# A change to a kernel

A Trainium2 kernel in raw Bass. Each change is traced through the code before it is run; then its result is given, and at the end why.

## The inputs

From the reference program:

~~~python
kernel_name = 'mk_seq_postln_d2_jaxref_r8_ff1b58'
~~~

The reference program's inputs, by name, type and shape:

~~~text
L0_attn_x: float32 [2, 512, 512]
L0_attn_wq: float32 [512, 4096]
L0_attn_wk: float32 [512, 1024]
L0_attn_wv: float32 [512, 1024]
L0_attn_wo: float32 [4096, 512]
L0_ffn_w1: float32 [1792, 512]
L0_ffn_mean_w1: float32 [1792, 512]
L0_ffn_w2: float32 [512, 1792]
L0_ffn_mean_w2: float32 [512, 1792]
L0_ffn_w3: float32 [1792, 512]
L0_ffn_mean_w3: float32 [1792, 512]
L1_attn_Wq: float32 [512, 512]
L1_attn_Wk: float32 [128, 512]
L1_attn_Wv: float32 [128, 512]
L1_attn_Wo: float32 [512, 512]
L1_ffn_Wg: float32 [1376, 512]
L1_ffn_Wu: float32 [1376, 512]
L1_ffn_Wd: float32 [512, 1376]
L1_ffn_ag: float32 [1376]
L1_ffn_au: float32 [1376]
L1_ffn_ad: float32 [512]
~~~

## The kernel

This version passes the check below. Parts that the changes do not touch are left out, as marked.

~~~python
import math
from contextlib import ExitStack
import numpy as np
import concourse.bass as bass
from concourse import mybir
F32 = mybir.dt.float32
F32R = mybir.dt.float32r
ALU = mybir.AluOpType
ACT = mybir.ActivationFunctionType
AX = mybir.AxisListType
P = 128
D = 512
DC = D // P
BATCH, SEQ = 2, 512
TOK = BATCH * SEQ
TT = TOK // P
QT = SEQ // P
# ... lines 18 to 21 left out
KVH1, G1, HD1 = 8, 4, 16
SCALE1 = 0.25
TOPK = 128
RESOLVED = P * 16
WINDOW = 15
SIDE = (WINDOW + 1) // 2
# ... lines 28 to 34 stand in the diff
NT0 = INT0 // P
NT1 = -(-INT1 // P)
FCOLS = 3 * D
MCH = 448
# ... lines 39 to 43 left out
def build_kernel(nc, x, attn0_w, ffn0_w, mean_w, attn1_w, ffn1_w, ad_rows, quant, consts, rope0, rope1, out):
    ctx = ExitStack()
    with ctx:
        def sem(name):
            return ctx.enter_context(nc.semaphore(name))
        with nc.sbuf_tensor("XT", [P, 8192], F32R) as XT:
            pass
        XT1 = ctx.enter_context(nc.sbuf_tensor("XT1", [P, 4096], F32R))
        SG = ctx.enter_context(nc.sbuf_tensor("SG", [P, 4096], mybir.dt.bfloat16))
        XT2 = ctx.enter_context(nc.sbuf_tensor("XT2", [P, 2048], F32R))
        AF = ctx.enter_context(nc.sbuf_tensor("AF", [P, 19300], F32))
        with nc.sbuf_tensor("AR", [P, 25600], F32R) as AR:
            pass
        AR1 = ctx.enter_context(nc.sbuf_tensor("AR1", [P, 10240], F32R))
        BF = ctx.enter_context(nc.sbuf_tensor("BF", [P, 15360], F32))
        PS = ctx.enter_context(nc.psum_tensor("PS", [P, 8, 512], F32))
        scr = nc.dram_tensor("rope_scratch", (BATCH, 5, 2, P, SEQ), F32, kind="Internal").ap()
        def f32(view):
            return view.bitcast(F32)
        y = AF[:, 0:4096].rearrange("p (t d) -> p t d", t=TT)
        ident = AF[:, 4096:4224]
        sums = AF[:, 4228:4231]
# ... lines 66 to 69 left out
        var = AF[:, 4308:4316]
# ... lines 71 to 98 left out
        xT = XT[:, 0:8192].rearrange("p (s c k) -> p s c k", s=2, c=DC)
# ... lines 100 to 111 left out
        W1 = {"q": AR1[:, 0:4096].rearrange("p (s h c k) -> p s h c k", s=2, h=4, c=DC),
# ... lines 113 to 117 left out
        above = SG[:, 0:1536].rearrange("p (r k) -> p r k", r=3)
        less_big = SG[:, 1536:2048]
        ident_b, big_b, negbig_b = SG[:, 2048:2176], SG[:, 2176:2304], SG[:, 2304:2432]
        kst = AR1[:, 0:4096].rearrange("p (h k) -> p h k", h=KVH1)
        OT1 = AR1[:, 4096:5120].rearrange("p (s h k) -> p s h k", s=2, h=4)
        ident_r, mask_r = AR1[:, 5120:5248], AR1[:, 5248:5376]
        S1 = [AF[:, base:base + 8192].rearrange("p (h k) -> p h k", h=16),
              BF[:, 0:8192].rearrange("p (h k) -> p h k", h=16)]
        rq = BF[:, 0:2048].bitcast(F32R).rearrange("p (r s k) -> p r s k", r=2, s=2)
        Vz = BF[:, 8192:12800].rearrange("p (j k) -> p j k", j=QT)
        work = BF[:, 12800:13312]
        o = base + 8192
        P1 = AF[:, o:o + 4096].rearrange("p (r h k) -> p r h k", r=2, h=4)
        PT1 = AF[:, o + 4096:o + 5120].rearrange("p (r k) -> p r k", r=2)
# ... lines 132 to 139 stand in the diff
        o += 48
        st["thr"] = small[:, o:o + 16]
        o += 16
# ... lines 143 to 154 stand in the diff
        junk = [AF[:, base + 14336:base + 14592].bitcast(mybir.dt.bfloat16), BF[:, 13312:13568].bitcast(mybir.dt.bfloat16)]
        rsum1, rinv1 = AF[:, 4528:4544], AF[:, 4544:4560]
        s_const = sem("s_const")
        s_ready = sem("s_ready")
        s_x = sem("s_x")
        s_out = sem("s_out")
        def wait(eng, s, v):
            if isinstance(v, int) and v <= 0:
                return
            eng.wait_ge(s, v)
        def mm3(dst, lhs, rhs, n, flags=True, more=False, first=True):
            k = 0
            last = None
            for c in range(n):
                for a, m in SPLIT_PASSES:
                    last = nc.tensor.matmul(dst, lhs(a, c), rhs(m, c), start=(first and k == 0),
                                            stop=(k == 3 * n - 1 and not more))
                    k += 1
            return last
        def names(tag, *ns):
            return {n: sem(f"{tag}_{n}") for n in ns}
        def turn_pe(pe, k):
            for t in range(TT):
                pe.wait_ge(T["fed"], TT * k + t + 1)
                wait(pe, T["low"], TT * k + t - 1 if t >= 2 else TT * k)
                for c in range(DC):
                    last = nc.tensor.transpose(PS[:, t % 2, c * P:(c + 1) * P], y[:, t, c * P:(c + 1) * P], ident)
# ... lines 182 to 202 left out
            nc.vector.tensor_scalar(var, mv[:, :, 1], EPS, None, ALU.add).then_inc(N["var"], 1)
# ... lines 204 to 207 left out
            nc.vector.tensor_tensor(nwt, rstd, rstd, ALU.mult).then_inc(N["var"], 1)
            dve.wait_ge(N["var"], v + 3)
            nc.vector.tensor_tensor(nwt, nwt, var, ALU.mult).then_inc(N["var"], 1)
            dve.wait_ge(N["var"], v + 4)
            nc.vector.tensor_scalar(nwt, nwt, -0.5, 1.5, ALU.mult, ALU.add).then_inc(N["var"], 1)
            dve.wait_ge(N["var"], v + 5)
            nc.vector.tensor_tensor(rstd, rstd, nwt, ALU.mult).then_inc(N["var"], 1)
# ... lines 215 to 226 left out
        N = names("norm", "stats", "aggr", "var", "sqrt")
# ... lines 228 to 467 left out
                nc.gpsimd.tensor_tensor(qs[:, slot, :], qs[:, slot, :], stab, ALU.mult).then_inc(R0["sin"], 1)
# ... lines 469 to 515 left out
        def dve_attn0(dve):
# ... lines 517 to 536 left out
                nc.vector.tensor_tensor(y[:, t, :], PS[:, 5, :], y[:, t, :], ALU.add).then_inc(A0["yadd"], 1)
# ... lines 538 to 557 left out
            def body(g, first, last_group):
                for u in range(NU):
# ... lines 560 to 569 left out
                    src = PS[:, 0:2, :].rearrange("p a (h k) -> p (a h) k", h=2)[:, :, k0 * P:256]
# ... lines 571 to 611 left out
        def sp_attn0(sp):
# ... lines 613 to 618 left out
            def weights(g):
                wait(sp, A0["wq_lo"], 4 * g)
                wait(sp, A0["wk_lo"], g)
                wait(sp, A0["wv_lo"], g)
# ... lines 623 to 628 left out
            def body(g, first, last_group):
                mean(g, 0)
                mean(g, 1)
                if not last_group:
                    weights(g + 1)
                for s in range(2, 6):
# ... lines 635 to 642 stand in the diff
            body(1, 1, False)
            body(2, 0, False)
            pairs = (nt - 1) // 2
            with eng.Fori(1, pairs) as p:
# ... lines 647 to 650 left out
        def sp_ffn(sp, F, nt, wdram, diff, before):
            def load(j, s, first):
                if not first:
                    if diff:
                        wait(sp, F["w2_lo"], j - 1)
                    else:
                        wait(sp, F["h_lo"], 2 * (j - 1))
# ... lines 658 to 669 left out
        def pool_ffn(pool, F, nt, diff):
# ... lines 671 to 682 left out
            def w13_lo(j, s):
# ... lines 684 to 687 left out
            def w2_lo(j, s):
# ... lines 689 to 691 left out
            def h_lo(j, s, b):
# ... lines 693 to 716 left out
        def ffn_combine(dve, F, j, s):
            dve.wait_ge(F["sign"], j + 1)
            for m in range(3):
                sl = slice(512 * m, 512 * (m + 1))
                last = nc.vector.scalar_tensor_tensor(raww[:, s, 0, sl], raww[:, s, 0, sl], coeff[:, m:m + 1],
                                                      raww[:, s, 1, sl], ALU.mult, ALU.add)
            last.then_inc(F["w"], 1)
        def act_ffn(act, F, nt, diff):
# ... lines 725 to 729 left out
            def w2_hi(j, s):
                wait(act, F["down"], TT * (j - 1))
                nc.scalar.activation(W2[:, s, 0], raww[:, s, 0, 1024:1536], ACT.Copy).then_inc(F["w2_hi"], 1)
            def silu(j, b, tile_scale):
                act.wait_ge(F["gate"], 2 * j + b + 1)
                wait(act, F["h"], 2 * (j - 1) + b + 1)
                nc.scalar.activation(sg[:, b], PS[:, 2 * b, :], ACT.Silu, scale=tile_scale).then_inc(F["silu"], 1)
            def h_hi(j, s, b):
# ... lines 738 to 755 left out
        def dve_ffn(dve, F, nt, diff, k):
# ... lines 757 to 768 left out
            def yadd(j, t):
                dve.wait_ge(F["down"], TT * j + t + 1)
                nc.vector.tensor_tensor(y[:, t, :], PS[:, 4 + t % 4, :], y[:, t, :], ALU.add).then_inc(F["yadd"], 1)
# ... lines 772 to 786 left out
        def pe_ffn(pe, F, nt):
            def gate(j, s, b):
                pe.wait_ge(F["w13_lo"], j + 1)
                wait(pe, F["h"], 2 * (j - 1) + b + 1)
                for m in range(2):
                    last = mm3(PS[:, 2 * b + m, :], lambda a, c: W13[:, s, a, m, c, :],
                               lambda q, c: xT[:, q, c, b * SEQ:(b + 1) * SEQ], DC)
                last.then_inc(F["gate"], 1)
            def down(j, s):
                pe.wait_ge(F["w2_lo"], j + 1)
                pe.wait_ge(F["h_lo"], 2 * j + 2)
                for t in range(TT):
                    wait(pe, F["yadd"], TT * j + t - 3)
                    mm3(PS[:, 4 + t % 4, :], lambda a, c: hT[:, s, a, t * P:(t + 1) * P],
                        lambda q, c: W2[:, s, q, :], 1).then_inc(F["down"], 1)
            def body(j, s, first):
                gate(j, s, 0)
                gate(j, s, 1)
                if not first:
                    down(j - 1, 1 - s)
# ... lines 807 to 818 stand in the diff
            n = x // 2
            i = TILES1[n] % QT if x < NB else 0
# ... lines 821 to 828 stand in the diff
            return 16 * min(x + 2, NB) + 32 * before(x) + 2 * h + side
        def keys_read(x, h=15):
            return (listed(x, h, 1) if tile_of(x)[1] > 0 else scored(x, h)) + 1
        def tcount(x, q, kb):
            return sum(4 * (tile_of(v)[1] + 1) for v in range(x)) + q * (tile_of(x)[1] + 1) + kb
        def sp_attn1(sp):
            assert NT0 % 2 == 0 and WO0 == 2 * FCOLS
            sp.wait_ge(F0["w2_lo"], NT0 - 1)
            sp.dma_start(raw[:, 0:WO0], attn1_w[:, 0:WO0]).then_inc(A1["raw_qkv"], 16)
            sp.wait_ge(F0["yadd"], TT * NT0)
# ... lines 839 to 850 stand in the diff
            sp.wait_ge(A1["v"], TT)
            for s in range(2):
                sp.wait_ge(A1[f"stored{s}"], 16 * NI)
            for x in range(NB):
                n, i, hf, W = tile_of(x)
                b = n // QT
                if x >= 3:
                    sp.wait_ge(A1["ring_full"], keys_read(x - 3))
                for low in (0, 64):
                    for j in range(2):
                        for a, s in enumerate((0, 0, 1)):
                            src = scr[b, 2 * hf + j, s].rearrange("(c h) t -> c h t", c=HD1)
                            sp.dma_start(f32(qst[x % 3][low + a * HD1:low + (a + 1) * HD1, 8 * j:8 * j + 8]),
                                         src[:, :, i * P:(i + 1) * P]).then_inc(A1[f"qst{x % 3}"], 16)
                if n % QT == 0:
# ... lines 866 to 879 stand in the diff
                    pe.wait_ge(A1["wk_lo"], 1)
                wait(pe, R1["cos"], r - 1)
                w = W1["q"][:, :, j] if j < 4 else W1["k"]
# ... lines 883 to 901 stand in the diff
                    two = (2 * pair, 2 * pair + 1)
                    for h in two:
                        nc.tensor.matmul(slot(scored(x, h))[:, 0:W], qst[x % 3][0:48, h, :],
                                         kst[0:48, 4 * hf + h // G1, 0:W], start=True, stop=False)
                    for h in two:
                        nc.tensor.matmul(slot(scored(x, h))[:, W - P:W], ident_r, mask_r, start=False, stop=True)\
                            .then_inc(A1["ring_full"], 1)
            def lists(x, h):
                n, i, hf, W = tile_of(x)
                q, k = qst[x % 3][:, h, :], kst[:, 4 * hf + h // G1, 0:W]
                mark = above[:, h % 3, 0:W]
                if h % 8 == 0:
                    pe.wait_ge(A1["kneg"], 2 * (n // QT) + hf + 1)
                over = slot(listed(x, h, 1))
                nc.tensor.matmul(over[:, 0:W], ident_b, less_big[:, 0:W], start=True, stop=False)
                pe.wait_ge(A1["above"], 16 * before(x) + h + 1)
# ... lines 918 to 921 left out
                nc.tensor.matmul(under[:, 0:W], q[0:48], k[0:48], start=False, stop=True).then_inc(A1["ring_full"], 1)
                nc.tensor.matmul(over[:, 0:W], q[64:112], k[64:112], start=False, stop=True).then_inc(A1["ring_full"], 1)
            def values(x, q):
                n, i, hf, W = tile_of(x)
                pe.wait_ge(A1["pnorm"], 4 * x + q + 1)
                for kb in range(i + 1):
                    tn = tcount(x, q, kb)
                    wait(pe, A1["pt"], tn - 1)
                    for h in range(G1):
                        last = nc.tensor.transpose(PS[:, 4 + tn % 2, h * P:(h + 1) * P],
# ... lines 932 to 936 left out
            def product(x, q, kb):
                n, i, hf, W = tile_of(x)
# ... lines 939 to 971 left out
        def act_weights1(act):
            act.wait_ge(F0["gate"], 2 * NT0)
            for h in range(4):
                split_hi(act, A1, "q", 0, h)
            act.wait_ge(F0["down"], TT * NT0)
            for k in ("k", "v"):
                split_hi(act, A1, k, 0)
        def act_attn1(act):
            split_hi(act, A1, "o", 0)
            def swap(r):
                src = PS[:, 6 + r % 2, :]
                act.wait_ge(R1["proj"], r + 1)
                wait(act, R1["rot"], r - 1)
                nc.scalar.activation(qs[0:64, r % 2, :], src[64:128, :], ACT.Copy)
                nc.scalar.activation(qs[64:128, r % 2, :], src[0:64, :], ACT.Copy).then_inc(R1["swap"], 1)
            swap(0)
            for r in range(NI):
                if r + 1 < NI:
# ... lines 990 to 1017 stand in the diff
                act.wait_ge(A1["nmax"], x + 1)
                un = 4 * x + q
                if un >= 2:
                    xx, qq = (x, q - 2) if q >= 2 else (x - 1, q + 2)
                    act.wait_ge(A1["turned"], tcount(xx, qq, tile_of(xx)[1]) + 1)
                for h in range(G1):
                    hd = 4 * q + h
                    kw = {} if i > 0 else {"accum_out": rsum1[:, hd:hd + 1]}
                    last = nc.scalar.activation(P1[:, q % 2, h, 0:W], S1[x % 2][:, hd, 0:W], ACT.Exp,
                                                bias=st["nmax"][:, x % 2, hd:hd + 1], scale=SCALE1, **kw)
                last.then_inc(A1["exp"], 1)
            def pt(x, q):
                for kb in range(tile_of(x)[1] + 1):
# ... lines 1031 to 1033 left out
                    nc.scalar.activation(PT1[:, tn % 2, :], PS[:, 4 + tn % 2, :], ACT.Copy).then_inc(A1["pt"], 1)
            for x in range(0, NB + 2):
# ... lines 1036 to 1053 left out
                if shown:
                    act.wait_ge(A1["tau"], xp + 1)
# ... lines 1056 to 1060 left out
                    pt(xp, 3)
        def pool_attn1(pool):
            for h in range(4):
                split_lo(pool, A1, "q", 0, h)
# ... lines 1065 to 1073 stand in the diff
                sl = P1[:, q % 2, :, 0:W]
                nc.gpsimd.tensor_tensor(sl, sl, rinv1[:, 4 * q:4 * q + 4].unsqueeze(2).to_broadcast([P, G1, W]),
                                        ALU.mult).then_inc(A1["pnorm"], 1)
# ... lines 1077 to 1083 stand in the diff
            negate(0, 1)
            for x in range(NB):
                for q in range(4):
                    norm(x, q)
                if x in (2 * QT - 2, 2 * QT - 1):
                    pool.wait_ge(A1["pnorm"], 4 * x + 4)
                    negate(1, x % 2)
# ... lines 1091 to 1101 stand in the diff
                dve.wait_ge(R1["cos"], r + 1)
                wait(dve, R1["hi"], r)
                wait(dve, R1["lo"], r)
                v.tensor_tensor(rot, tcos, qs[:, r % 2, :], ALU.add).then_inc(R1["rot"], 1)
                if r + 1 < NI:
                    cos(r + 1)
# ... lines 1108 to 1116 stand in the diff
            v.memset(gap, 1.0).then_inc(A1["tiny"], 1)
            tiny = [2]
            def step(ins):
                ins.then_inc(A1["tiny"], 1)
                tiny[0] += 1
                dve.wait_ge(A1["tiny"], tiny[0])
            def evac(x, q):
                n, i, hf, W = tile_of(x)
                if x >= 2:
                    dve.wait_ge(A1["exp"], 4 * (x - 2) + q + 1)
                    if tile_of(x - 2)[1] > 0:
                        dve.wait_ge(A1["final"], 4 * before(x - 2) + q + 1)
                for h in range(4 * q, 4 * q + 4):
                    k = scored(x, h)
# ... lines 1131 to 1175 stand in the diff
                    step(v.tensor_tensor(st["scaled"], st["scaled"], st["square"], ALU.mult))
                    step(v.tensor_scalar(st["err"], a, aim, None, ALU.subtract))
                    step(v.tensor_tensor(st["step"], st["scaled"], st["err"], ALU.mult))
                    step(v.tensor_tensor(st["err"], st["err"], st["err"], ALU.mult))
# ... lines 1180 to 1192 stand in the diff
                W = tile_of(x)[3]
                for side in range(2):
                    k = listed(x, h, side)
                    dve.wait_ge(A1["ring_full"], k + 1)
                    v.max(best[:, h, SIDE * side:SIDE * side + SIDE], PS[:, k % 4, 0:W]).then_inc(A1["ring_free"], 1)
            def cut(x):
                n, i, hf, W = tile_of(x)
                missing, below, over = st["square"], st["err"], st["scaled"]
                rows = missing.unsqueeze(2).to_broadcast([P, 16, 16])
                dve.wait_ge(A1["above"], 16 * (before(x) + 1))
                step(v.tensor_scalar(missing, acc[:, 2], -1.0, float(TOPK), ALU.mult, ALU.add))
                step(v.tensor_tensor(hit, at_tau.unsqueeze(1).to_broadcast([P, 16, 16]), rows, ALU.is_equal))
                dve.wait_ge(A1["ring_free"], listed(x, 15, 1) + 1)
# ... lines 1206 to 1208 left out
                step(v.tensor_tensor(st["tau"][:, x % 2], below, over, ALU.subtract))
# ... lines 1210 to 1212 left out
                v.tensor_reduce(flag_row, val.rearrange("p h s -> p (h s)"), AX.X, ALU.add).then_inc(A1["cut"], 1)
            def resolve(x):
                n, i, hf, W = tile_of(x)
# ... lines 1216 to 1235 left out
                v.tensor_copy(flag_row, flag_row).then_inc(A1["tau"], 1)
            def final(x, q):
                n, i, hf, W = tile_of(x)
                dve.wait_ge(A1["exp"], 4 * x + q + 1)
                if i > 0:
                    for h in range(4 * q, 4 * q + 4):
                        pr = P1[:, q % 2, h % 4, 0:W]
                        last = v.scalar_tensor_tensor(pr, S1[x % 2][:, h, 0:W], st["tau"][:, x % 2, h:h + 1], pr,
# ... lines 1244 to 1247 left out
            for x in range(-1, NB + 2):
# ... lines 1249 to 1255 left out
                for h in range(16):
# ... lines 1257 to 1266 left out
                    if done >= 0 and h == 15:
                        dve.wait_ge(A1["yproj"], done + 1)
                        t = TILES1[done]
                        v.tensor_tensor(y[:, t, :], PS[:, 7, :], y[:, t, :], ALU.add).then_inc(A1["yadd"], 1)
# ... lines 1271 to 1273 left out
                if 0 <= xp < NB and xp % (2 * QT) == 0:
# ... lines 1275 to 1277 left out
                    dve.wait_ge(A1["tiny"], 1)
                    dst = Vz.rearrange("p j (v c) -> p j v c", c=P + HD1)[:, :, :, 0:HD1]
                    src = Vc[:, b * QT:(b + 1) * QT, :].rearrange("p j (v c) -> p j v c", c=HD1)
                    v.tensor_copy(dst, src).then_inc(A1["vz"], 1)
                if topk:
                    resolve(xp)
                elif 0 <= xp < NB:
                    v.memset(st["tau"][:, xp % 2], 0.0).then_inc(A1["tau"], 1)
                for q in range(4):
                    if 0 <= xp < NB:
                        final(xp, q)
                    if x + 1 < NB:
# ... lines 1290 to 1295 stand in the diff
        block = ctx.enter_context(nc.Block())
        @block.sync
        def _(sp):
            for t in range(TT):
                sp.dma_start(y[:, t, :], x[t * P:(t + 1) * P, :]).then_inc(s_x, 16)
            sp.dma_start(ident, consts[:, 0:128]).then_inc(s_const, 16)
            sp.dma_start(mask0, consts[:, 128:384]).then_inc(s_const, 16)
            sp.dma_start(AF[:, base + WCOLS:base + WCOLS + 1024], rope0).then_inc(s_const, 16)
            sp_attn0(sp)
            def free0(sp, slot):
# ... lines 1306 to 1309 left out
                else:
                    sp.wait_ge(A0["mean_abs"], 6 * KVH0)
                    sp.wait_ge(A0["yadd"], NU * KVH0)
# ... lines 1313 to 1355 left out
        def _(pool):
# ... lines 1357 to 1359 left out
            pool.wait_ge(F1["ad"], 16)
            pool_ffn(pool, F1, NT1, False)
        @block.vector
        def _(dve):
            nc.vector.memset(ones, 1.0).then_inc(s_ready, 1)
            for t in range(TT):
                dve.wait_ge(s_x, 16 * TT)
# ... lines 1367 to 1375 left out
            dve_ffn(dve, F0, NT0, True, 2)
            norm_dve(dve, 2)
            dve_attn1(dve)
            norm_dve(dve, 3)
# ... lines 1380 to 1385 stand in the diff
    neg = np.float32(NEG)
    prev = np.where(i[None, :] > i[:, None], np.float32(0), neg)
# ... lines 1388 to 1394 stand in the diff
        return np.concatenate([np.cos(ang), np.sin(ang) * sign], axis=1).astype(np.float32)
    half0 = HD0 // 2
    f0 = (np.float32(10000.0) ** (-np.arange(half0, dtype=np.float32) / np.float32(half0))).astype(np.float32)
    f1 = (np.float32(1.0) / np.float32(10000.0) ** (np.arange(0, HD1, 2, dtype=np.float32) / np.float32(HD1)))
# ... lines 1399 to 1401 left out
def _normal_quantile(p):
    lo, hi = -8.0, 8.0
    for _ in range(60):
        mid = 0.5 * (lo + hi)
        lo, hi = (mid, hi) if 0.5 * (1.0 + math.erf(mid / math.sqrt(2.0))) < p else (lo, mid)
    return 0.5 * (lo + hi)
def _quantiles():
    q = np.arange(P)[:, None] + P * np.arange(1, QT)[None, :] + 1.0
    z = np.vectorize(_normal_quantile)(1.0 - AIM / q)
    slope = 0.25 * np.sqrt(2 * np.pi) * np.exp(z * z / 2) / q
    j = np.arange(SIDE)
# ... lines 1413 to 1419 stand in the diff
def _layout(i):
    wq, wk, wv = (_chunks(np.asarray(i[k])) for k in ("L0_attn_wq", "L0_attn_wk", "L0_attn_wv"))
    wo = np.asarray(i["L0_attn_wo"]).reshape(KVH0, G0, P, D).transpose(0, 2, 1, 3).reshape(KVH0, P, G0 * D)
    wq = wq.reshape(KVH0, G0, P, DC * P).transpose(0, 2, 1, 3).reshape(KVH0, P, G0 * DC * P)
# ... lines 1424 to 1429 left out
        return np.concatenate([g, u, w2.T.reshape(nt, P, D)], axis=2)
# ... lines 1431 to 1448 left out
    consts, rope0, rope1 = _constants()
# ... lines 1450 to 1464 left out
~~~

## The check

Each version is built for the chip and then run in the instruction-level simulator with its race detector on. The run must end, and the outputs must be finite and agree with the reference within bounds. A version can fail by a data race, a semaphore race, a deadlock, NaN or inf, wrong values, a read of memory that it has not written, or a refusal by the build. The simulator fills memory that was never written with NaN and refuses most reads of bytes that still belong to an earlier tile.

## Change 1, to the kernel above

~~~diff
--- before.py
+++ after.py
@@ -28,7 +28,7 @@
 AIM = TOPK
 BIG = 2.0 ** 126
 NONE = 99.0
-ROUNDS = 4
+UPDATES = 3
 PRIOR = 100.0
 ACC_OF = (0, 1, 0, 2)
 INT0, INT1 = 1792, 1376
@@ -132,8 +132,25 @@
         Vc = AF[:, o + 5120:o + 6144].rearrange("p (t k) -> p t k", t=TT)
         assert o + 6144 <= 19300
         bigs = AF[:, base + WCOLS + 1280:base + WCOLS + 1920]
+        picks = AF[:, 15104:15752]
+        same_head = picks[:, 512:640]
+        def half(view):
+            return view.bitcast(mybir.dt.bfloat16)
+        rotb = half(BF[:, 2048:4608]).rearrange("p (r k) -> p r k", r=5 * BATCH)
+        wide = half(BF[:, 4608:5376]).rearrange("p (j k) -> p j k", j=QT - 1)
+        gram = half(BF[:, 5376:6912]).rearrange("p (b j i k) -> p b j i k", b=BATCH, j=4, i=QT - 1)
+        ksum = half(BF[:, 6912:7008]).rearrange("p (b j i h) -> p b j i h", b=BATCH, j=4, i=QT - 1)
+        quad = half(BF[:, 7008:7392]).rearrange("p (r i k) -> p r i k", r=2, i=QT - 1)
+        spread_of = half(BF[:, 7392:7648])
+        one_head = half(BF[:, 7648:7652])
+        one_col = half(BF[:, 7652:7653])[:, 0:1]
+        mean0, msq0, var0, two_sd = (BF[:, 12800 + 192 * k:12992 + 192 * k].rearrange("p (i h) -> p i h", i=QT - 1)
+                                     for k in (0, 1, 2, 3))
+        first_thr, first_slope = (SG[:, 2560 + 384 * k:2944 + 384 * k].bitcast(F32).rearrange("p (i h) -> p i h", i=QT - 1)
+                                  for k in (0, 1))
+        SUMS = PS[:, 4, P:512].rearrange("p (s i b j h) -> p s i b j h", s=2, i=QT - 1, b=BATCH, j=4)
         small = BF[:, 13824:15360]
-        names16 = ("nslope", "step", "drop", "scaled", "square", "err", "spread", "msum", "mdiff", "vsum")
+        names16 = ("step", "drop", "scaled", "square", "err")
         st = {n: small[:, 16 * k:16 * k + 16] for k, n in enumerate(names16)}
         o = 16 * len(names16)
         acc = small[:, o:o + 48].rearrange("p (r h) -> p r h", r=3)
@@ -143,12 +160,12 @@
         for n in ("nthr", "rmax", "nmax", "tau"):
             st[n] = small[:, o:o + 32].rearrange("p (r h) -> p r h", r=2)
             o += 32
-        stat6 = small[:, o:o + 96].rearrange("p (h s) -> p h s", h=16)
-        ztab = small[:, o + 96:o + 102]
-        at_tau, at_gap = small[:, o + 102:o + 118], small[:, o + 118:o + 134]
-        flag_row = small[:, o + 134:o + 135]
-        flag_int = small[0:1, o + 135:o + 136].bitcast(mybir.dt.int32)
-        o += 136
+        inv_n = small[:, o:o + 3]
+        ztab = small[:, o + 4:o + 10]
+        at_tau, at_gap = small[:, o + 10:o + 26], small[:, o + 26:o + 42]
+        flag_row = small[:, o + 42:o + 43]
+        flag_int = small[0:1, o + 43:o + 44].bitcast(mybir.dt.int32)
+        o += 44
         best, hit, val, gap = (small[:, o + 256 * k:o + 256 * k + 256].rearrange("p (h s) -> p h s", h=16) for k in range(4))
         o += 1024
         assert o <= 1536
@@ -635,8 +652,9 @@
                     mean(g, s)
             groups(sp, body)
         def ffn_sems(tag):
-            return names(tag, "raw0", "raw1", "d", "sign", "w", "w13_hi", "w13_lo", "w2_hi", "w2_lo", "gate", "silu", "h",
-                         "h_hi", "h_lo", "down", "yadd", "ad")
+            own = ("d", "sign", "w") if tag == "f0" else ("ad", "w")
+            return names(tag, *own, "raw0", "raw1", "w13_hi", "w13_lo", "w2_hi", "w2_lo", "gate", "silu", "h",
+                         "h_hi", "h_lo", "down", "yadd")
         F0, F1 = ffn_sems("f0"), ffn_sems("f1")
         def tiles(eng, nt, body):
             body(0, 0, True)
@@ -807,12 +825,23 @@
             tiles(pe, nt, body)
             down(nt - 1, (nt - 1) % 2)
         A1 = names("a1", "raw_qkv", "raw_wo", "wq_hi", "wq_lo", "wk_hi", "wk_lo", "wv_hi", "wv_lo", "wo_hi", "wo_lo",
-                   "tables", "vproj", "v", "vz", "stored0", "stored1", "kst00", "kst01", "kst02", "kst03",
-                   "kst10", "kst11", "kst12", "kst13", "qst0", "qst1", "qst2", "mask", "mask_r",
-                   "ring_full", "ring_free", "kneg", "above", "tiny", "stat", "nmax", "thr", "acc", "cut", "tau",
+                   "tables", "vproj", "v", "vz", "stored0", "stored1", "kst0", "kst1", "kst2", "kst3", "qst0", "qst1", "qst2", "mask", "mask_r",
+                   "ring_full", "ring_free", "kneg", "above", "tiny", "nmax", "thr", "acc", "cut", "tau",
                    "flag_ps", "exp", "final", "rinv", "pnorm", "turned", "pt", "pv", "o_hi", "o_lo", "yproj", "yadd")
         R1 = names("r1", "proj", "swap", "cos", "sin", "rot", "hi", "lo")
+        B1 = names("b1", "picks", "rotb", "wide_ps", "wide", "gram_ps", "gram", "turn_ps", "quad", "sums_ps",
+                   "var", "two_sd", "first")
         NI = 5 * BATCH
+        def chunk(r):
+            return r // 5, (r + 4) % 5
+        def wait_first(eng, x):
+            eng.wait_ge(B1["first"], 1)
+        def first_of(table, x):
+            n, i, hf, W = tile_of(x)
+            c = 32 * (n // QT) + 16 * hf
+            return table[:, i - 1, c:c + 16]
+        def blocks():
+            return [(i, j) for i in range(1, QT) for j in range(i)]
         NB = 2 * TT
         TILES1 = [0, 1, 2, 3, 5, 6, 7, 4]
         def tile_of(x):
@@ -821,8 +850,6 @@
             return n, i, x % 2, (i + 1) * P
         def before(x):
             return sum(1 for v in range(x) if tile_of(v)[1] > 0)
-        def stat_keys(i):
-            return P * min(i, 2)
         def scored(x, h):
             return 16 * x + 32 * before(x - 1) + h
         def listed(x, h, side):
@@ -839,12 +866,14 @@
             sp.dma_start(raw[:, WO0:WCOLS], attn1_w[:, WO0:WCOLS]).then_inc(A1["raw_wo"], 16)
             sp.dma_start(AF[:, rope1_at:rope1_at + 1024], rope1).then_inc(A1["tables"], 16)
             sp.dma_start(ztab, quant[:, 0:6]).then_inc(A1["mask"], 16)
+            sp.dma_start(inv_n, quant[:, 40:43]).then_inc(A1["mask"], 16)
+            sp.dma_start(picks, consts[:, 1536:2184]).then_inc(A1["mask"], 16)
             sp.dma_start(at_tau, quant[:, 8:24]).then_inc(A1["mask"], 16)
             sp.dma_start(at_gap, quant[:, 24:40]).then_inc(A1["mask"], 16)
             sp.dma_start(bigs, consts[:, 896:1536]).then_inc(A1["mask"], 16)
             sp.dma_start(mask0[:, 0:P], consts[:, 768:896]).then_inc(A1["mask"], 16)
             for r in range(NI):
-                b, j = r // 5, r % 5
+                b, j = chunk(r)
                 sp.wait_ge(R1["lo"], r + 1)
                 for s in range(2):
                     sp.dma_start(scr[b, j, s], f32(rq[:, r % 2, s, :])).then_inc(A1[f"stored{r % 2}"], 16)
@@ -866,14 +895,63 @@
                     for g in range(4):
                         if x >= 2:
                             sp.wait_ge(A1["ring_full"], keys_read(x - 2, G1 * g + G1 - 1))
+                        elif x == 1:
+                            sp.wait_ge(A1["ring_full"], scored(0, G1 * g + G1 - 1) + 1)
                         for low in (0, 64):
                             for a, s in enumerate((0, 1, 0)):
                                 src = scr[b, 4, s].rearrange("(c h) t -> c h t", c=HD1)
                                 sp.dma_start(f32(kst[low + a * HD1:low + (a + 1) * HD1, 4 * hf + g]),
-                                             src[:, 4 * hf + g]).then_inc(A1[f"kst{hf}{g}"], 16)
+                                             src[:, 4 * hf + g]).then_inc(A1[f"kst{g}"], 16)
         def pe_attn1(pe):
+            def keys_wide(b):
+                pe.wait_ge(B1["picks"], 3)
+                pe.wait_ge(B1["rotb"], 5 * b + 1)
+                wait(pe, B1["gram"], 4 * b)
+                for j in range(QT - 1):
+                    nc.tensor.matmul(PS[:, j, :], rotb[:, 5 * b, j * P:(j + 1) * P], spread_of, start=True, stop=True)\
+                        .then_inc(B1["wide_ps"], 1)
+            def keys_gram(b):
+                pe.wait_ge(B1["wide"], 3 * b + 3)
+                for g in range(4):
+                    if g == 3:
+                        wait(pe, B1["quad"], 4 * b)
+                    for i, j in blocks():
+                        lhs = wide[:, j, g * P:(g + 1) * P]
+                        nc.tensor.matmul(PS[:, g, (i - 1) * P:i * P], lhs, lhs, start=j == 0, stop=j == i - 1)
+                    for i, j in blocks():
+                        last = nc.tensor.matmul(PS[:, g, 3 * P + i:3 * P + i + 1], wide[:, j, g * P:(g + 1) * P],
+                                                one_col, start=j == 0, stop=j == i - 1)
+                    last.then_inc(B1["gram_ps"], 1)
+            def turned_queries(r):
+                b, g = chunk(r)
+                k = 4 * b + g
+                pe.wait_ge(B1["rotb"], r + 1)
+                pe.wait_ge(B1["gram"], 4 * b + 4)
+                wait(pe, B1["quad"], k)
+                for i in range(1, QT):
+                    last = nc.tensor.matmul(PS[:, 3, (i - 1) * P:i * P], gram[:, b, g, i - 1],
+                                            rotb[:, r, i * P:(i + 1) * P], start=True, stop=True)
+                last.then_inc(B1["turn_ps"], 1)
+            def moment_sums(r):
+                b, g = chunk(r)
+                k = 4 * b + g
+                pe.wait_ge(B1["quad"], k + 1)
+                for i in range(1, QT):
+                    nc.tensor.matmul(SUMS[:, 0, i - 1, b, g], quad[:, k % 2, i - 1], one_head, start=True, stop=True)
+                    last = nc.tensor.matmul(SUMS[:, 1, i - 1, b, g], rotb[:, r, i * P:(i + 1) * P],
+                                            ksum[:, b, g, i - 1], start=True, stop=True)
+                last.then_inc(B1["sums_ps"], 1)
+            def moments(r):
+                if r >= 3 and (r - 3) % 5 == 0 and r - 3 < NI:
+                    keys_wide((r - 3) // 5)
+                if r >= 5 and (r - 5) % 5 == 0 and r - 5 < NI:
+                    keys_gram((r - 5) // 5)
+                if 0 <= r - 5 < NI and (r - 5) % 5:
+                    turned_queries(r - 5)
+                if 0 <= r - 6 < NI and (r - 6) % 5:
+                    moment_sums(r - 6)
             for r in range(NI):
-                b, j = r // 5, r % 5
+                b, j = chunk(r)
                 if j < 4:
                     pe.wait_ge(A1["wq_lo"], j + 1)
                 else:
@@ -883,19 +961,21 @@
                 mm3(PS[:, 6 + r % 2, :], lambda a, c: w[:, a, c, :], lambda m, c: xT[:, m, c, b * SEQ:(b + 1) * SEQ],
                     DC).then_inc(R1["proj"], 1)
                 t = r - 2
-                if t < 0:
-                    continue
-                pe.wait_ge(A1["wv_lo"], 1)
-                wait(pe, A1["v"], t - 1)
-                mm3(PS[:, 4 + t % 2, 0:P], lambda a, c: xT[:, a, c, t * P:(t + 1) * P],
-                    lambda m, c: W1["v"][:, m, c, :], DC).then_inc(A1["vproj"], 1)
+                if t >= 0:
+                    pe.wait_ge(A1["wv_lo"], 1)
+                    wait(pe, A1["v"], t - 1)
+                    mm3(PS[:, 4 + t % 2, 0:P], lambda a, c: xT[:, a, c, t * P:(t + 1) * P],
+                        lambda m, c: W1["v"][:, m, c, :], DC).then_inc(A1["vproj"], 1)
+                moments(r)
+            for r in range(NI, NI + 7):
+                moments(r)
             pe.wait_ge(A1["mask_r"], 6)
             def slot(k):
                 wait(pe, A1["ring_free"], k - 3)
                 return PS[:, k % 4]
             def scores(x, q):
                 n, i, hf, W = tile_of(x)
-                pe.wait_ge(A1[f"kst{hf}{q}"], 96 * (n // QT + 1))
+                pe.wait_ge(A1[f"kst{q}"], 96 * (2 * (n // QT) + hf + 1))
                 if q == 0:
                     pe.wait_ge(A1[f"qst{x % 3}"], 16 * 12 * (x // 3 + 1))
                 for pair in range(2 * q, 2 * q + 2):
@@ -990,28 +1070,42 @@
                     swap(r + 1)
                 act.wait_ge(R1["rot"], r + 1)
                 wait(act, A1[f"stored{r % 2}"], 32 * (r // 2))
+                wait(act, B1["rotb"], r - 1)
                 nc.scalar.activation(rq[:, r % 2, 0, :], rot, ACT.Copy).then_inc(R1["hi"], 1)
+                if r % 5 == 2:
+                    b = r // 5
+                    wait(act, B1["gram_ps"], 4 * b)
+                    for j in range(QT - 1):
+                        act.wait_ge(B1["wide_ps"], 3 * b + j + 1)
+                        nc.scalar.activation(wide[:, j, :], PS[:, j, :], ACT.Copy).then_inc(B1["wide"], 1)
                 t = r - 2
                 if t < 0:
                     continue
                 act.wait_ge(A1["vproj"], t + 1)
                 nc.scalar.activation(Vc[:, t, :], PS[:, 4 + t % 2, 0:P], ACT.Copy).then_inc(A1["v"], 1)
             act.wait_ge(A1["vproj"], TT)
-            act.wait_ge(A1["mask"], 80)
+            act.wait_ge(A1["mask"], 112)
             nc.scalar.activation(ident_r, ident, ACT.Copy).then_inc(A1["mask_r"], 1)
             nc.scalar.activation(mask_r, mask0[:, 0:P], ACT.Copy).then_inc(A1["mask_r"], 1)
             nc.scalar.activation(ident_b, ident, ACT.Copy).then_inc(A1["mask_r"], 1)
             nc.scalar.activation(less_big, bigs[:, 0:SEQ], ACT.Copy).then_inc(A1["mask_r"], 1)
             nc.scalar.activation(big_b, bigs[:, SEQ:SEQ + P], ACT.Copy).then_inc(A1["mask_r"], 1)
             nc.scalar.activation(negbig_b, bigs[:, SEQ:SEQ + P], ACT.Copy, scale=-1.0).then_inc(A1["mask_r"], 1)
+            act.wait_ge(B1["var"], 1)
+            nc.scalar.activation(two_sd, var0, ACT.Sqrt, scale=4.0).then_inc(B1["two_sd"], 1)
             def count(x, r):
                 n, i, hf, W = tile_of(x)
-                act.wait_ge(A1["thr"], ROUNDS * before(x) + r + 1)
-                first = 16 * ((ROUNDS - 1) * before(x) + r)
+                if r == 0:
+                    act.wait_ge(B1["first"], 1)
+                wait(act, A1["thr"], UPDATES * before(x) + r)
+                nthr = first_of(first_thr, x) if r == 0 else st["nthr"][:, x % 2]
+                first = 16 * (UPDATES * before(x) + r)
                 for h in range(16):
+                    if r == 0:
+                        act.wait_ge(A1["ring_free"], scored(x, h) + 1)
                     wait(act, A1["acc"], first + h - 1)
                     nc.scalar.activation(junk[h % 2][:, 0:W], S1[x % 2][:, h, 0:W], ACT.Sign,
-                                         bias=st["nthr"][:, x % 2, h:h + 1],
+                                         bias=nthr[:, h:h + 1],
                                          accum_out=acc[:, ACC_OF[r], h:h + 1]).then_inc(A1["acc"], 1)
             def exp(x, q):
                 n, i, hf, W = tile_of(x)
@@ -1065,9 +1159,18 @@
             for k in ("k", "v", "o"):
                 split_lo(pool, A1, k, 0)
             pool.wait_ge(A1["tables"], 16)
-            for r in range(NI):
+            pool.wait_ge(A1["mask"], 112)
+            nc.gpsimd.tensor_copy(spread_of, picks[:, 0:512]).then_inc(B1["picks"], 1)
+            nc.gpsimd.tensor_copy(one_head, picks[:, 640:648]).then_inc(B1["picks"], 1)
+            def sin(r):
                 pool.wait_ge(R1["swap"], r + 1)
                 nc.gpsimd.tensor_tensor(qs[:, r % 2, :], qs[:, r % 2, :], stab, ALU.mult).then_inc(R1["sin"], 1)
+            sin(0)
+            for r in range(NI):
+                if r + 1 < NI:
+                    sin(r + 1)
+                pool.wait_ge(R1["hi"], r + 1)
+                nc.gpsimd.tensor_copy(rotb[:, r, :], f32(rq[:, r % 2, 0, :])).then_inc(B1["rotb"], 1)
             def norm(x, q):
                 n, i, hf, W = tile_of(x)
                 pool.wait_ge(A1["rinv"], 4 * x + q + 1)
@@ -1077,7 +1180,7 @@
             def negate(b, hf):
                 k = kst[64:112, 4 * hf:4 * hf + 4]
                 for g in range(4):
-                    pool.wait_ge(A1[f"kst{hf}{g}"], 96 * (b + 1))
+                    pool.wait_ge(A1[f"kst{g}"], 96 * (2 * b + hf + 1))
                 nc.gpsimd.tensor_scalar(k, f32(k), -1.0, None, ALU.mult).then_inc(A1["kneg"], 1)
                 pool.wait_ge(A1["kneg"], 2 * b + hf + 1)
             negate(0, 0)
@@ -1091,11 +1194,33 @@
         def dve_attn1(dve):
             v = nc.vector
             nc.vector.memset(Vz, 0.0).then_inc(A1["tiny"], 1)
+            nc.vector.memset(one_col, 1.0).then_inc(B1["picks"], 1)
             dve.wait_ge(A1["tables"], 16)
             def cos(r):
                 dve.wait_ge(R1["swap"], r + 1)
                 wait(dve, R1["rot"], r)
                 v.tensor_tensor(tcos, PS[:, 6 + r % 2, :], ctab, ALU.mult).then_inc(R1["cos"], 1)
+            def gram_masked(b):
+                for g in range(4):
+                    dve.wait_ge(B1["gram_ps"], 4 * b + g + 1)
+                    v.tensor_tensor(gram[:, b, g], PS[:, g, 0:3 * P].rearrange("p (i k) -> p i k", i=QT - 1),
+                                    same_head.unsqueeze(1).to_broadcast([P, QT - 1, P]), ALU.mult)
+                    v.tensor_tensor(ksum[:, b, g], picks[:, 640:648].unsqueeze(1).to_broadcast([P, QT - 1, 8]),
+                                    PS[:, g, 3 * P + 1:3 * P + QT].unsqueeze(2).to_broadcast([P, QT - 1, 8]),
+                                    ALU.mult).then_inc(B1["gram"], 1)
+            def quadratic(r):
+                b, g = chunk(r)
+                k = 4 * b + g
+                dve.wait_ge(B1["turn_ps"], k + 1)
+                wait(dve, B1["sums_ps"], k - 1)
+                v.tensor_tensor(quad[:, k % 2], PS[:, 3, 0:3 * P].rearrange("p (i k) -> p i k", i=QT - 1),
+                                rotb[:, r, P:SEQ].rearrange("p (i k) -> p i k", i=QT - 1), ALU.mult)\
+                    .then_inc(B1["quad"], 1)
+            def moments(r):
+                if r >= 5 and (r - 5) % 5 == 0 and r - 5 < NI:
+                    gram_masked((r - 5) // 5)
+                if 0 <= r - 5 < NI and (r - 5) % 5:
+                    quadratic(r - 5)
             cos(0)
             for r in range(NI):
                 dve.wait_ge(R1["sin"], r + 1)
@@ -1108,9 +1233,12 @@
                 dve.wait_ge(R1["hi"], r + 1)
                 v.tensor_tensor(rq[:, r % 2, 1, :], rot, f32(rq[:, r % 2, 0, :]), ALU.subtract)\
                     .then_inc(R1["lo"], 1)
+                moments(r)
+            for r in range(NI, NI + 5):
+                moments(r)
             dve.wait_ge(A1["v"], TT)
             dve.wait_ge(A1["wo_lo"], 1)
-            dve.wait_ge(A1["mask"], 80)
+            dve.wait_ge(A1["mask"], 112)
             dve.wait_ge(A1["mask_r"], 6)
             for s in range(2):
                 dve.wait_ge(A1[f"stored{s}"], 16 * NI)
@@ -1131,45 +1259,38 @@
                     dve.wait_ge(A1["ring_full"], k + 1)
                     v.tensor_scalar(S1[x % 2][:, h, 0:W], PS[:, k % 4, 0:W], 0.0, TAKEN, ALU.add, ALU.max,
                                     accum_out=st["rmax"][:, x % 2, h:h + 1]).then_inc(A1["ring_free"], 1)
-                if i > 0:
-                    for h in range(4 * q, 4 * q + 4):
-                        dve.wait_ge(A1["ring_free"], scored(x, h) + 1)
-                        v.bn_stats(stat6[:, h, :], S1[x % 2][:, h, 0:stat_keys(i)]).then_inc(A1["stat"], 1)
             def start(x):
                 n, i, hf, W = tile_of(x)
                 dve.wait_ge(A1["ring_free"], scored(x, 15) + 1)
                 v.tensor_scalar(st["nmax"][:, x % 2], st["rmax"][:, x % 2], -SCALE1, None, ALU.mult)\
                     .then_inc(A1["nmax"], 1)
-                if i == 0:
-                    return
-                N = stat_keys(i)
-                dve.wait_ge(A1["stat"], 16 * before(x) + 16)
-                me, mo, ve, vo = (stat6[:, :, k] for k in (1, 4, 2, 5))
-                step(v.tensor_tensor(st["msum"], me, mo, ALU.add))
-                step(v.tensor_tensor(st["mdiff"], me, mo, ALU.subtract))
-                step(v.tensor_tensor(st["mdiff"], st["mdiff"], st["mdiff"], ALU.mult))
-                step(v.tensor_tensor(st["vsum"], ve, vo, ALU.add))
-                step(v.scalar_tensor_tensor(st["vsum"], st["mdiff"], N / 4.0, st["vsum"], ALU.mult, ALU.add))
-                step(v.scalar_tensor_tensor(st["spread"], st["msum"], -0.5, st["rmax"][:, x % 2], ALU.mult, ALU.add))
-                step(v.tensor_scalar(st["spread"], st["spread"], 0.36, 1e-30, ALU.mult, ALU.max))
-                step(v.reciprocal(st["scaled"], st["spread"]))
-                step(v.scalar_tensor_tensor(st["vsum"], st["vsum"], 1.0 / N, st["scaled"], ALU.mult, ALU.mult))
-                step(v.tensor_tensor(st["spread"], st["spread"], st["vsum"], ALU.add))
-                step(v.tensor_scalar(st["step"], st["spread"], ztab[:, i - 1:i], None, ALU.mult))
-                step(v.tensor_scalar(st["nslope"], st["spread"], ztab[:, 2 + i:3 + i], None, ALU.mult))
-                v.scalar_tensor_tensor(st["nthr"][:, x % 2], st["msum"], -0.5, st["step"], ALU.mult, ALU.add)\
-                    .then_inc(A1["thr"], 1)
+            def first_thresholds():
+                table = lambda t: t.unsqueeze(2).to_broadcast([P, QT - 1, 64])
+                sums = PS[:, 4, P:512].rearrange("p (s i h) -> p s i h", s=2, i=QT - 1)
+                dve.wait_ge(B1["sums_ps"], 4 * BATCH)
+                step(v.tensor_tensor(mean0, sums[:, 1], table(inv_n), ALU.mult))
+                step(v.tensor_tensor(var0, sums[:, 0], table(inv_n), ALU.mult))
+                step(v.tensor_tensor(msq0, mean0, mean0, ALU.mult))
+                step(v.tensor_tensor(var0, var0, msq0, ALU.subtract))
+                v.tensor_scalar(var0, var0, 1e-30, None, ALU.max).then_inc(B1["var"], 1)
+                dve.wait_ge(B1["two_sd"], 1)
+                v.tensor_tensor(first_slope, two_sd, table(ztab[:, 3:6]), ALU.mult)
+                step(v.tensor_tensor(first_thr, two_sd, table(ztab[:, 0:3]), ALU.mult))
+                v.tensor_tensor(first_thr, first_thr, mean0, ALU.subtract).then_inc(B1["first"], 1)
             def update(x, r):
                 n, i, hf, W = tile_of(x)
                 aim = 2.0 * AIM - W
                 a, before_a, t = acc[:, ACC_OF[r]], acc[:, ACC_OF[r - 1]], st["nthr"][:, x % 2]
-                dve.wait_ge(A1["acc"], 16 * ((ROUNDS - 1) * before(x) + r + 1))
+                slope = first_of(first_slope, x)
+                dve.wait_ge(A1["acc"], 16 * (UPDATES * before(x) + r + 1))
+                if r == 0:
+                    dve.wait_ge(B1["first"], 1)
                 if r < 2:
-                    step(v.scalar_tensor_tensor(st["step"], a, aim, st["nslope"], ALU.subtract, ALU.mult))
+                    step(v.scalar_tensor_tensor(st["step"], a, aim, slope, ALU.subtract, ALU.mult))
                 else:
                     step(v.tensor_tensor(st["drop"], before_a, a, ALU.subtract))
                     step(v.tensor_tensor(st["scaled"], st["step"], st["drop"], ALU.mult))
-                    step(v.scalar_tensor_tensor(st["scaled"], st["nslope"], PRIOR, st["scaled"], ALU.mult, ALU.add))
+                    step(v.scalar_tensor_tensor(st["scaled"], slope, PRIOR, st["scaled"], ALU.mult, ALU.add))
                     step(v.tensor_tensor(st["square"], st["drop"], st["drop"], ALU.mult))
                     step(v.tensor_scalar(st["square"], st["square"], PRIOR, None, ALU.add))
                     step(v.reciprocal(st["square"], st["square"]))
@@ -1180,13 +1301,14 @@
                     step(v.scalar_tensor_tensor(st["step"], st["err"], (WINDOW - 1.0) ** 2 + 1, st["step"],
                                                 ALU.is_gt, ALU.mult))
                 if r < 2:
-                    v.tensor_tensor(t, t, st["step"], ALU.add).then_inc(A1["thr"], 1)
+                    v.tensor_tensor(t, first_of(first_thr, x) if r == 0 else t, st["step"], ALU.add)\
+                        .then_inc(A1["thr"], 1)
                 else:
                     v.scalar_tensor_tensor(st["thr"], t, -1.0, st["step"], ALU.mult, ALU.subtract).then_inc(A1["thr"], 1)
             def mark(x, h):
                 n, i, hf, W = tile_of(x)
                 if h == 0:
-                    dve.wait_ge(A1["thr"], ROUNDS * (before(x) + 1))
+                    dve.wait_ge(A1["thr"], UPDATES * (before(x) + 1))
                 v.tensor_scalar(above[:, h % 3, 0:W], S1[x % 2][:, h, 0:W], st["thr"][:, h:h + 1], 0.0,
                                 ALU.is_ge, ALU.add, accum_out=acc[:, 2, h:h + 1]).then_inc(A1["above"], 1)
             def pick(x, h):
@@ -1290,6 +1412,8 @@
                         evac(x + 1, q)
                     if search and q == 2:
                         update(x, 2)
+                if x == -1:
+                    first_thresholds()
                 if x + 1 < NB:
                     start(x + 1)
         CONST_DMAS = 3
@@ -1380,6 +1504,10 @@
             dve.wait_ge(F1["ad"], 16)
             dve_ffn(dve, F1, NT1, False, 4)
             norm_dve(dve, 4, turns=False)
+def _picks():
+    c, h = np.arange(P) // 8, np.arange(P) % 8
+    spread = [(c[:, None] == c[None, :]) & (h[:, None] == 2 * j + h[None, :] // G1) for j in range(4)]
+    return spread + [h[:, None] == h[None, :], h[:, None] == np.arange(8)[None, :]]
 def _constants():
     i = np.arange(P)
     ident = np.eye(P, dtype=np.float32)
@@ -1388,7 +1516,7 @@
     diag = np.where(i[None, :] <= i[:, None], np.float32(0), neg)
     consts = np.concatenate([ident, prev, diag, np.zeros((P, 384), np.float32),
                              np.maximum(diag, np.float32(DROPPED)),
-                             np.full((P, SEQ), -BIG), BIG * ident], axis=1).astype(np.float32)
+                             np.full((P, SEQ), -BIG), BIG * ident, *_picks()], axis=1).astype(np.float32)
     def table(inv_freq, freq_of_row):
         ang = np.arange(SEQ, dtype=np.float32)[None, :] * inv_freq[freq_of_row][:, None]
         sign = np.where(np.arange(P) < 64, np.float32(-1), np.float32(1))[:, None]
@@ -1413,7 +1541,8 @@
     at_tau = np.concatenate([np.where(j < SIDE - 1, j + 1, NONE), -j])
     at_gap = np.concatenate([np.where(j < SIDE - 1, j + 1, NONE), np.where(j < SIDE - 1, -1 - j, 0)])
     where = np.broadcast_to(np.concatenate([at_tau, at_gap]), (P, 4 * SIDE))
-    return np.concatenate([-0.5 * z, -slope, np.zeros((P, 2)), where], axis=1).astype(np.float32)
+    return np.concatenate([-0.5 * z, -slope, np.zeros((P, 2)), where,
+                           np.broadcast_to(1.0 / (P * np.arange(1, QT)), (P, QT - 1))], axis=1).astype(np.float32)
 def _chunks(w):
     n = w.shape[1] // P
     return w.reshape(DC, P, n, P).transpose(2, 1, 0, 3)
~~~

### Trace

1. The diff in order.
- `ROUNDS = 4` becomes `UPDATES = 3`.
- New views: `picks` at AF 15104:15752; `rotb` to `one_col` in BF 2048:7653; four 192-word tables in BF 12800:13568; `first_thr`/`first_slope` in SG 2560:3328; `SUMS` in PSUM bank 4, columns 128:512.
- `small` is repacked, and the FFN semaphores are trimmed.
- `kst{hf}{g}` becomes `kst{g}`, `stat` goes, and B1 adds 12 semaphores. `chunk(r)` puts keys first.
- SP: two more `mask` DMAs and a wait at x == 1.
- PE: gram, turned queries and sums. ACT: `wide`, `two_sd`, a new `count`. Pool: casts. DVE: gram masking, quadratic, `first_thresholds`, `update`.
- Host tables grow.

2. Sizes.
- `small`: 80+48+16+128+44+1024 = 1340, within 1536.
- `rotb` 2560 words = 10·512 bf16; `wide` 768; `gram` 1536; `ksum` 96; `quad` 384; `spread_of` 256. They abut without overlap.
- `SUMS` is 2·3·2·4·8 = 384 columns.
- `consts` was 1536 wide and gains 512+128+8, giving 2184. `quant` is 3+3+2+32+3 = 43, so 40:43 exists.
- `mask` has seven DMAs = 112, matching all three waits.

3. Can shared `kst{g}` be met by the wrong DMAs? Loads occur at x = 0, 1, 8, 9, each 96 per g.
- At x = 1, SP waits `scored(0, 4g+3) + 1`, and that score was issued after PE saw 96.
- At x = 9, SP waits for `listed(7, ...)` = 144+32·before(7)+2h+1. `scored(8, 15)` is 128+32·before(7)+15, which is lower, so PE has already passed its wait for 288.
- At x = 8, `listed(6, ...)` lies behind `scored(7, ...)`.
No two batches are in flight together.

4. Threshold counts. `thr` now gains 3 per tile, from updates 0, 1 and 2. `acc` gains 16·3 as before. `count(x,0)` no longer has the increment from `start`. It waits `thr >= 3*before(x)`, which closes the earlier reads of `acc`, plus `first >= 1` and `ring_free >= scored(x,h)+1`, which covers the S1 write. `update(x,0)` writes `nthr` from `first_thr`, and `count(x,1)` waits one more `thr`. The removed `stat` waits guarded only the removed `bn_stats`.

5. Pipeline deadlock?
- r=0: PE needs `wk_lo`. Pool and ACT reach the k split without needing a projection, so it arrives.
- r=3: `keys_wide(0)` needs `picks` 3 and `rotb` 1. Pool does `sin(1)` and then the copy for r=0. ACT issues `swap(1)` before `hi(0)`, so the copy arrives.
- ACT r=2 waits `wide_ps` 1..3 from PE r=3. PE r=3 needs `v` only at 0 and `cos` 2.
- PE r=6 `turned_queries(1)` waits `gram` 4 from DVE r=5, which lies behind `cos(6)`. That needs `proj` 7, issued just before the moments on PE.
- Middle, r=8: `keys_wide(1)` needs `gram` 4 and `rotb` 6. ACT r=7 needs `proj` 9, already issued.
- r=10: `keys_gram(1)` with g=3 waits `quad` 4 from DVE r=9.
- End: PE r=15 runs `moment_sums(9)` and DVE r=14 runs `quadratic(9)`. `sums_ps` reaches 8 and `first_thresholds` is released.
No cycle.

6. Buffer reuse. `rq` half 0 is rewritten at r only after `rotb >= r-1`, so the Pool read of r-2 is complete. `quad[k%2]` waits `sums_ps >= k-1`. `wide` for b=1 waits `gram_ps >= 4`. Bank 3 is rewritten by g=3 only after `quad` 4, and `turned_queries` waits for `quad >= k`. The BF scratch lies in S1[1], first filled by `evac(1)` after `first_thresholds`. `two_sd` overlaps `junk[1]`, which `count` writes only after `first`. `picks` lies in P1's range, and P1 is first written after `nmax`, behind the last gram. What the left-out address lines place at AF 15104 during the rotary phase is not printed.

7. Who supplies `picks` to DVE? DVE waits `gram_ps`. PE waited for `picks` 3, which includes two Pool increments made after `mask >= 112`, so the chain holds. SG aliases XT, but `first_thr` is written after `A1["v"] >= TT` and `mask_r`, when all projections are over. `one_col` is memset after DVE has passed all F0 additions.

8. PSUM groups. In `keys_gram`, i=3 runs j=0,1,2 consecutively and each group closes before the next `start`. The Trainium skill's PSUM page says `first_mm` clears the bank's bits and not its data, so finished columns survive. The same holds when `vproj` opens groups in bank 4 beside finished sums.

9. Bank 4 across engines: can `moment_sums` write it while ACT reads `PS[:, 4, 0:P]`?
- `moment_sums(1)` at PE r=7 waits `quad` 1 from DVE r=6, which waited `hi` 7. ACT's copy of Vc(4) follows `hi(6)` on its queue, and nothing printed makes PE wait for `v` 5 there.
- `moment_sums(3)` against Vc(6) is the same.
- `moment_sums(2)` can write only after `v >= 5`, before Vc(6), which lies behind `swap(9)` and PE's r=9 projection.
The bytes are disjoint (0:128 against 128:512), so no data clash. In time, ACT needs only a 128-column copy after `hi(6)`. DVE must do a 512-element `lo` and then a 384-element product before PE may write. By those lengths the copy ends well before. There is no semaphore guard on the bank, which the PSUM page asks for, but no actual overlap.

10. Operands. `ksum` and `quad` each read one PSUM tensor. Pool touches only SBUF. Every added matmul pairs bf16 with bf16, and outputs fit one bank.

11. Values. The gram sums key blocks j < i, masked to equal heads, so q·G·q is the sum of squared scores. `ksum` gives the plain sum, and `inv_n` = 1/(128·i). `first_thr` = 2sd·(-0.5z) - mean is the negated threshold. `first_of` offset 32b+16hf matches the order (b j h). Variance is floored at 1e-30 before Sqrt.

12. Semaphores: net +4 (12 added; 4 `kst`, 1 `stat` and 3 FFN removed). The total is not printed.

13. Forecast: a pass. The riskiest access is `moment_sums` writing bank 4 near ACT's `Vc` copy. The disjoint columns and the chain `hi`, `lo`, `quad` keep them apart in time, though a checker demanding strict bank ordering could object.

Verdict before the run: it passes the check (chance of passing: 64 in 100).

### Result

The version failed with a data race.

~~~text
PsumBankConflict: PSUM bank conflict (core 0): PE WRITE(PS) and the earlier Activation READ(PS) both use PSUM bank 4, partitions 0-31, and nothing orders them: the earlier instruction is Activation instruction #922 and engine PE is only synchronized with Activation instructions through #921.
Prior Instruction I-9140 : ACT Activation wait:S[a1_vproj]>=5 out=[dt.float32@AF_set+18432:[[19300, 128], [1, 128]]] in=[dt.float32@PS_set+2048:[[4096, 128], [1, 128]], 0, 1, 0] func=ActivationFunctionType.Copy  update:S[a1_v]++1
Current Instruction I-3294 :  PE Matmult wait:S[b1_quad]>=1 out=[dt.float32@PS_set+2176:[[4096, 128], [1, 8]]] in=[dt.bfloat16@BF_set+15296:[[30720, 128], [1, 8]], dt.bfloat16@BF_set+14016:[[30720, 128], [1, 128]]] start_tensor_calc=True stop_tensor_calc=True tile_size=(128, 128) tile_position=(0, 0) 
~~~

## Trying a fix

Step 9 found this pair and dismissed it on durations. `Vc(4)` is Activation #922, waiting `a1_vproj` 5; the `moment_sums(1)` matmul waits only `b1_quad` 1, so PE knows Activation through #921. It needs `v` 5. `moment_sums(3)` needs `v` 7, while `moment_sums(2)` must not wait for 7.

~~~diff
--- before.py
+++ after.py
@@ -937,4 +937,5 @@
                 k = 4 * b + g
                 pe.wait_ge(B1["quad"], k + 1)
+                pe.wait_ge(A1["v"], 5 if r < 3 else 7)
                 for i in range(1, QT):
                     nc.tensor.matmul(SUMS[:, 0, i - 1, b, g], quad[:, k % 2, i - 1], one_head, start=True, stop=True)
~~~

`v` 5 comes from ACT r=6, whose `swap(7)` needs the projection PE issued before its r=7 moments. `v` 7 comes from ACT r=8, whose `swap(9)` needs the r=9 projection, also issued by then. `moment_sums(2)` already precedes `Vc(6)` through that projection. The waits therefore close no cycle, and `Vc(7)` reads bank 5. The remaining risk is a second fault behind this one, such as the unprinted use of the `picks` range or the values. Chance of passing: 77 in 100.

The patched version failed with a data race.

~~~text
RaceCondition: Serialization hazard (Pool instruction with Q7 core 4 reading SBUF partitions 64-79 then Pool instruction with Q7 core 0 reading SBUF partitions 64-79): the earlier instruction is Pool instruction #401 and engine Pool is only synchronized with Pool instructions through #399 when the current instruction issues; two Q7 cores both reading, or both writing, the same 16 SBUF partitions at the same time can corrupt data and hang the Pool engine (seen on trn2 hardware). Make the Pool engine wait for the earlier instruction's completion before it issues the current one.
Earlier instruction:
I-12142 :  PL TensorCopy wait:S[r1_hi]>=10 out=[dt.bfloat16@BF_set+8704:[[30720, 128], [1, 512]]] in=[dt.float32@BF_set+1024:[[15360, 128], [1, 512]]]  update:S[b1_rotb]++1
Current instruction:
[cut]
~~~

### A second try, on top of the first

The PSUM fault is gone, and another that it hid now shows. The earlier instruction waits `r1_hi` 10: the last `rotb` cast, Pool #401. Before it come `sin(9)`, #399, and the cast for r=8, #400. The current instruction is cut, but the next printed Pool compute is `negate(0, 0)`, whose `kst[64:112]` starts at partition 64, so core 0 serves 64-79, where the cast uses core 4. Its only wait, `kst{g}`, descends from `stored`, hence from `rot` and `sin`, reaching #399 and no cast. The added `tensor_copy` to `rotb` set it off, since `sin` was formerly last. Pool has to wait for all ten `rotb` increments before the first `negate`; one wait there covers both missing casts. Later shifts of start partition already wait for `kneg` or `pnorm`.

~~~diff
--- before.py
+++ after.py
@@ -1185,4 +1185,5 @@
                 nc.gpsimd.tensor_scalar(k, f32(k), -1.0, None, ALU.mult).then_inc(A1["kneg"], 1)
                 pool.wait_ge(A1["kneg"], 2 * b + hf + 1)
+            pool.wait_ge(B1["rotb"], NI)
             negate(0, 0)
             negate(0, 1)
~~~

`rotb` gains one per cast, so `NI` counts exactly ten and includes #401. The casts need only `hi` and nothing from `negate`, so the wait cannot deadlock. `negate(0, 1)` follows the `kneg` wait, and the `norm` calls follow it too. The run has now passed the whole rotary phase for Pool; what remains open is the search itself: the threshold tables, the shared `kst{g}` counts and the output values. Chance of passing: 80 in 100.

The patched version passed the check.

The run confirms both orders under the race detector; the patched version was not run on a chip. The second try's "reaching #399 and no cast" says too much: the chain through `stored` includes everything on Pool up to #399, so it includes the casts up to r=7. Only those for r=8 and r=9 were missing. It cures both faults. The `v` 7 half was never tested alone: the first message named only the pair that `v` 5 closes. From `moment_sums(4)` on the new wait adds no order, since PE already waited there. What is given up is the freedom of the sums to pass a `Vc` copy, and of the first `negate` to pass the last casts.

## Why change 1 failed

The deciding rule is the Trainium skill's PSUM page: guard by bank and quadrant, not by address. Before the change bank 4 held no moment sums, and `wait(pe, A1["v"], t - 1)` matched the two alternating banks.

The second fault has its own rule, as the message puts it: two Q7 cores both reading, or both writing, the same 16 SBUF partitions at the same time can corrupt data; and the Trainium skill's GPSIMD page says that consecutive Pool instructions are no barrier between Q7 cores. The cores are counted from the operand's start partition, so when a shift of start puts two different cores on the same 16 partitions, both reading or both writing, the later Pool instruction needs a wait for the completion of the earlier, or an explicit drain between them. Before the change the chain through `stored` reached the last `sin`.

On a chip, simultaneous access raises `PSUM_COLLISION` and can corrupt data. Whether these two overlap is unclear: the copy's waits are met before `quad` can rise, so it probably ends first, but no semaphore guarantees this (not run).

The trace in hindsight. Step 9 wrote "nothing printed makes PE wait for `v` 5 there", then closed the suspicion with "By those lengths the copy ends well before" and "no actual overlap". Durations were taken as an order, while the check counts unordered accesses to one bank.

The same step's "`moment_sums(3)` against Vc(6) is the same" is a second unordered pair, which the patched version closes with `v` 7. Its reasoning for `moment_sums(2)` holds, and a wait for 7 there would deadlock.

Step 13 carried the error on by calling the objection one of a checker "demanding strict bank ordering".

The second fault was missed altogether. Step 10 says "Pool touches only SBUF" and step 6 follows the casts only as readers of `rq`. No step compares the casts' start partition with that of `kst[64:112]` in `negate`, or asks which Pool instruction the `kst{g}` wait reaches. The diff showed both: the loop now ends in a cast, and SP's stores wait for `lo`, not for `rotb`.

To carry over. When a change adds an engine write to a PSUM bank that another engine still reads in the same quadrants, find the semaphore that covers the last such read, counted by instruction. Disjoint columns or a short copy do not replace it. When it appends a Pool instruction, ask the same of later ones that start at another partition and put a different core on partitions it uses.
